# A change to a kernel

A Trainium2 kernel in raw Bass. Each change is traced through the code before it is run; then its result is given, and at the end why.

## The inputs

From the reference program:

~~~python
kernel_name = 'mk_xattn_seq_d1_seqx_r2_a89edc'
_drawn_inputs = setup_inputs
def setup_inputs(seed: int=0):
    np.random.seed(seed)
    _w = jnp.asarray
    def _rec_inputs():
        import jax
        import jax.numpy as jnp
        _rk = jax.random.key(seed)
        x = -0.0003929 + 0.9999 * jax.random.normal(jax.random.fold_in(_rk, 1), (16, 512, 512), jnp.float32)
        _lenS = 512 - jax.random.randint(jax.random.fold_in(_rk, 7), (16,), 0, max(1, 512 // 4) + 1, jnp.int32)
        _lenS2 = 512 - jax.random.randint(jax.random.fold_in(_rk, 8), (16,), 0, max(1, 512 // 4) + 1, jnp.int32)
        _ctx_1024P = jax.random.normal(jax.random.fold_in(_rk, 11), (16, 16, 512), jnp.float32)
        _ctx_1024c = jax.random.dirichlet(jax.random.fold_in(_rk, 511), 0.3 * jnp.ones((16,), jnp.float32), (16, 512))
        _ctx_1024t = jnp.einsum('bsk,bkd->bsd', _ctx_1024c, _ctx_1024P)
        _ctx_1024t = _ctx_1024t * jax.lax.rsqrt(jnp.mean(jnp.square(_ctx_1024t)) + 1e-12) * 0.953939
        ctx_1024 = 0.000227908 + 0.99994 * (_ctx_1024t + 0.3 * jax.random.normal(jax.random.fold_in(_rk, 611), (16, 512, 512), jnp.float32))
        itok_BxS_0_255 = jax.random.randint(jax.random.fold_in(_rk, 12), (16, 512), 0, 128, jnp.int32)
        return (x, ctx_1024, itok_BxS_0_255)
    x, ctx_1024, itok_BxS_0_255 = _rec_inputs()
    def _L0_xattn_setup():
        import jax, jax.numpy as jnp
        import numpy as np
        import math
        EPS_RMS = 1.1920929e-07
        EPS_DEN = 1e-06
        def rmsnorm(x, gamma):
            ms = jnp.mean(x * x, axis=-1, keepdims=True)
            return x * jax.lax.rsqrt(ms + EPS_RMS) * gamma
        key = jax.random.key(seed)
        ks = jax.random.split(key, 8)
        B, T, K, D = (4, 2048, 128, 512)
        x_tokens = jax.random.normal(ks[0], (B, T, D), dtype=jnp.float32)
        ctx = jax.random.normal(ks[1], (B, K, D), dtype=jnp.float32)
        idx = jnp.sort(jax.random.randint(ks[2], (B, T), 0, K), axis=-1)
        s = 1.0 / math.sqrt(D)
        Wq = jax.random.normal(ks[3], (D, D), dtype=jnp.float32) * s
        Wk = jax.random.normal(ks[4], (D, D), dtype=jnp.float32) * s
        Wv = jax.random.normal(ks[5], (D, D), dtype=jnp.float32) * s
        Wo = jax.random.normal(ks[6], (D, D), dtype=jnp.float32) * s
        return {'x_tokens': x_tokens, 'ctx': ctx, 'ctx_index_per_token': idx, 'gamma_q': jnp.ones((D,), jnp.float32), 'gamma_kv': jnp.ones((D,), jnp.float32), 'Wq': Wq, 'Wk': Wk, 'Wv': Wv, 'Wo': Wo}
    _L0_xattn_all = _L0_xattn_setup()
    _L0_xattn_in = {k: v for k, v in _L0_xattn_all.items() if k in ('gamma_q', 'gamma_kv', 'Wq', 'Wk', 'Wv', 'Wo')}
    del _L0_xattn_all
    return {'x': x, 'ctx_1024': ctx_1024, 'itok_BxS_0_255': itok_BxS_0_255, 'L0_xattn_gamma_q': _L0_xattn_in['gamma_q'], 'L0_xattn_gamma_kv': _L0_xattn_in['gamma_kv'], 'L0_xattn_Wq': _L0_xattn_in['Wq'], 'L0_xattn_Wk': _L0_xattn_in['Wk'], 'L0_xattn_Wv': _L0_xattn_in['Wv'], 'L0_xattn_Wo': _L0_xattn_in['Wo']}
def setup_inputs(seed=0):
    import zlib
    import numpy as np
    out = dict(_drawn_inputs(seed))
    spreads = {'L0_xattn_gamma_q': (1.0, 0.2), 'L0_xattn_gamma_kv': (1.0, 0.2)}
    factors = {}
    for name, (base, spread) in spreads.items():
        noise = np.random.default_rng([zlib.crc32(name.encode()), seed]).standard_normal(out[name].shape)
        drawn = base * np.exp(spread * noise) if base else spread * noise
        out[name] = jnp.asarray(drawn.astype(out[name].dtype))
    for name, factor in factors.items():
        out[name] = (out[name] * factor).astype(out[name].dtype)
    return out
~~~

## The kernel

This version passes the check below. Parts that the changes do not touch are left out, as marked.

~~~python
from contextlib import ExitStack
import concourse.bass as bass
from concourse import mybir
F32 = mybir.dt.float32
F32R = mybir.dt.float32r
BF16 = mybir.dt.bfloat16
I32 = mybir.dt.int32
ALU = mybir.AluOpType
ACT = mybir.ActivationFunctionType
AX = mybir.AxisListType
EPS_RMS = 1.1920929e-07
EPS_DEN = 1e-06
B, S, D, NK, NH = 16, 512, 512, 512, 16
P = 128
HD = D // NH
C = D // P
G = C
KT = NK // P
KF = P + 2
GUARD = EPS_DEN * HD
WQ, WK, WV, WO = range(4)
HI, LO = 0, 1
TERMS = ((HI, HI), (LO, HI), (HI, LO))
def xattn_program(nc, xT, cT, c128T, idx, gq, gkv, wqT, wkT, wvT, woT, outT):
# ... lines 25 to 28 left out
    with ExitStack() as ctx:
        def sb(name, shape, dt=F32, where=ctx):
            return where.enter_context(nc.sbuf_tensor(name, shape, dt))
# ... lines 32 to 36 left out
        ones = sb("ones", [P, P])
# ... lines 38 to 67 left out
        x_in = sb("x_in", [P, 2, S])
        x_hi = sb("x_hi", [P, C, S], F32R)
        x_lo = sb("x_lo", [P, C, S], F32R)
        x_sq = sb("x_sq", [P, S])
# ... lines 72 to 84 stand in the diff
        v128 = sb("v128", [P, G, B])
        weights = stage[:].rearrange("p a (b v) s -> p (a b) v s", v=2)
# ... lines 87 to 93 stand in the diff
        r = sb("r", [P, 2, S])
        on_hi_n = sb("on_hi_n", [P, C, S], F32R)
        on_lo_n = sb("on_lo_n", [P, C, S], F32R)
        res = sb("res", [P, 2, S])
        ps = ctx.enter_context(nc.psum_tensor("ps", [P, 8, 512], F32))
        w_part = (w_hi, w_lo)
# ... lines 100 to 113 left out
        x_loaded, res_loaded, stored, keys_moved = (two(n) for n in
                                                    ("x_loaded", "res_loaded", "stored", "keys_moved"))
        ctx_loaded, idx_loaded_n = one("ctx_loaded idx_loaded_n")
        s_done, av_done, last_key_done, q_done, k_done, v_done, o_done, ss_done, guard_done, v128_done = one(
            "s_done av_done last_key_done q_done k_done v_done o_done ss_done guard_done v128_done")
        m_ready, e1_ready, o_ready, acc_ready, den_step, r_ready, guard_ready, last_key_built = one(
            "m_ready e1_ready o_ready acc_ready den_step r_ready guard_ready last_key_built")
        rms_step, mask_step, k_lo_ready, q_lo_ready, out_ready, v128_ready = one(
            "rms_step mask_step k_lo_ready q_lo_ready out_ready v128_ready")
        w_ready, x_hi_ready, x_sq_ready, csq_ready, root_ready, kn_hi_ready, k_hi_ready = one(
            "w_ready x_hi_ready x_sq_ready csq_ready root_ready kn_hi_ready k_hi_ready")
        q_hi_ready, v_ready, on_hi_ready = one("q_hi_ready v_ready on_hi_ready")
        settled_count, x_lo_ready, x_sum_step, e_ready, on_ready, on_lo_ready, zeroed = one(
            "settled_count x_lo_ready x_sum_step e_ready on_ready on_lo_ready zeroed")
        CHUNK_TERMS = [(c, pw, pm) for c in range(C) for pw, pm in TERMS]
        def project(out, w, g, moving_hi, moving_lo):
            moving = (moving_hi, moving_lo)
            for n, (c, part_w, part_m) in enumerate(CHUNK_TERMS):
# ... lines 132 to 147 stand in the diff
            sp.wait_ge(k_lo_ready, c * 2 + half + 1)
            settled(sp)
            for u in range(2):
                for quad in range(4):
                    j = 2 * u + quad % 2
                    sp.dma_start(
                        keys[HD * quad:HD * (quad + 1), :].rearrange("p (g j) l k -> p g j l k", j=4)
                        [:, 2 * half:2 * half + 2, j].bitcast(F32),
# ... lines 156 to 238 stand in the diff
            if not (isinstance(b, int) and b == 0 and s == 0):
                pe.wait_ge(m_ready, b * 8 + 2 * s + u - 1)
            if u == 0:
                pe.wait_ge(q_lo_ready, b * 4 + s + 1)
                pe.wait_ge(keys_moved[s // 2], b * 128 + 128)
            for v in range(2):
                for part in (HI, LO):
                    last = nc.tensor.matmul(ps[:, 2 * u + v], keys[:, 4 * s + 2 * u + v, part, 0:P],
                                            queries[:, 2 * s + u], start=part == HI, stop=part == LO)
            last.then_inc(s_done, 1)
        def sums(pe, b, g):
            if not (isinstance(b, int) and b == 0 and g == 0):
                pe.wait_ge(o_ready, b * 4 + g)
            if g == 0:
                pe.wait_ge(v_ready, b + 1)
                if not (isinstance(b, int) and b == 0):
                    pe.wait_ge(den_step, b * 3 - 2)
            pe.wait_ge(w_ready, b * 8 + 2 * g + 2)
            for j in range(4):
                h = 4 * g + j
                nc.tensor.matmul(ps[HD * j:HD * (j + 1), AV], values[:, HD * h:HD * (h + 1)],
                                 weights[:, (2 * g + j // 2) % 4, j % 2], start=True, stop=True)
            for j in range(4):
                last = nc.tensor.matmul(ps[HD * j:HD * (j + 1), DEN], den_rows[:, g],
                                        weights[:, (2 * g + j // 2) % 4, j % 2],
                                        start=g == 0, stop=g == G - 1)
            last.then_inc(av_done, 1)
        def last_key_scores(pe, b, s):
            pe.wait_ge(last_key_built, b * 2 + s // 2 + 1)
# ... lines 268 to 390 stand in the diff
            if u == 0 and s == 0:
                dve.wait_ge(mask_step, b * 4 + 4)
            if not (isinstance(b, int) and b == 0 and s < 2):
                dve.wait_ge(av_done, b * 4 + s - 1)
            nc.vector.scalar_tensor_tensor(
                out=weights[:, (2 * s + u) % 4], in0=ps[:, 2 * u:2 * u + 2], scalar=0.0,
                in1=mask[:, par].unsqueeze(1).broadcast_to([P, 2, S]),
                op0=ALU.max, op1=ALU.mult).then_inc(m_ready, 1)
        def masked_last_key(dve, b, par, s):
            dve.wait_ge(last_key_done, b * 4 + s + 1)
# ... lines 401 to 419 stand in the diff
            else:
                dve.wait_ge(acc_ready, b * 4 + g)
# ... lines 422 to 432 stand in the diff
            if g == 0:
                dve.wait_ge(den_step, b * 3 + 3)
            if not (isinstance(b, int) and b == 0 and g < 2):
# ... lines 436 to 447 stand in the diff
                dve.wait_ge(last_key_done, c * 4 + 2 * half - 2)
            for u in range(2):
                for part in (HI, LO):
# ... lines 451 to 455 left out
                    last = nc.vector.tensor_copy(dst, src.bitcast(F32))
            last.then_inc(last_key_built, 1)
        def rms_sum(dve, k, n):
            dve.wait_ge(csq_ready, k + 1)
            if not (isinstance(k, int) and k == 0):
# ... lines 461 to 470 stand in the diff
            nc.vector.tensor_tensor(rms_t[:, 0:n], rms_r[:, 0:n], rms_r[:, 0:n], ALU.mult).then_inc(rms_step, 1)
            dve.wait_ge(rms_step, k * 8 + 4)
            nc.vector.scalar_tensor_tensor(out=rms_t[:, 0:n], in0=rms_t[:, 0:n], scalar=-0.5, in1=rms_a[:, 0:n],
                                           op0=ALU.mult, op1=ALU.mult).then_inc(rms_step, 1)
            dve.wait_ge(rms_step, k * 8 + 5)
            nc.vector.scalar_tensor_tensor(out=rms_t[:, 0:n], in0=rms_t[:, 0:n], scalar=1.5, in1=rms_r[:, 0:n],
                                           op0=ALU.add, op1=ALU.mult).then_inc(rms_step, 1)
            dve.wait_ge(rms_step, k * 8 + 6)
# ... lines 479 to 484 stand in the diff
        def keys_low(dve, c, half):
# ... lines 486 to 498 stand in the diff
            dve.wait_ge(idx_loaded_n, c * 16 + 16)
            if not (isinstance(c, int) and c == 0):
# ... lines 501 to 504 left out
            nc.vector.scalar_tensor_tensor(out=out, in0=idx_in[:], scalar=low, in1=out,
                                           op0=ALU.is_ge, op1=ALU.mult).then_inc(mask_step, 1)
        def make_mask_keys(dve, c, par):
# ... lines 508 to 595 stand in the diff
            nc.scalar.activation(w, w, ACT.Square).then_inc(w_ready, 1)
        def x_high(act, c, k):
            act.wait_ge(x_loaded[k % 2], c * 32 + 16 * (k // 2) + 16)
            if k == 0 and not (isinstance(c, int) and c == 0):
                act.wait_ge(q_done, c * 4)
            nc.scalar.activation(x_hi[:, k], x_in[:, k % 2], ACT.Copy).then_inc(x_hi_ready, 1)
        def x_square(act, c, k):
            if k == 0:
                if not (isinstance(c, int) and c == 0):
                    act.wait_ge(guard_done, c)
            elif k > 1:
                act.wait_ge(x_sum_step, c * 3 + k - 1)
            elif not (isinstance(c, int) and c == 0):
                act.wait_ge(x_sum_step, c * 3)
            nc.scalar.activation(x_sum[:] if k == 0 else x_sq[:], x_in[:, k % 2], ACT.Square)\
                .then_inc(x_sq_ready, 1)
        def ctx_square(act, k, n):
# ... lines 613 to 618 stand in the diff
            nc.scalar.activation(rms_y[:, 0:n], rms_a[:, 0:n], ACT.Sqrt).then_inc(root_ready, 1)
        def kn_high(act, k, n):
            act.wait_ge(rms_step, k * 8 + 7)
# ... lines 622 to 626 left out
            nc.scalar.activation(kn_hi[:, :, 0:n], ctx_in[:, :, 0:n], ACT.Copy).then_inc(kn_hi_ready, 1)
        def keys_high(act, c, half):
            act.wait_ge(k_done, c * 2 + half + 1)
# ... lines 630 to 690 stand in the diff
            kn_high(act, 0, B)
            for k in range(C):
                x_high(act, 0, k)
                x_square(act, 0, k)
# ... lines 695 to 706 stand in the diff
        def x_low(pool, c, k):
            pool.wait_ge(x_hi_ready, c * 4 + k + 1)
            nc.gpsimd.tensor_tensor(x_lo[:, k], x_in[:, k % 2], x_hi[:, k].bitcast(F32), ALU.subtract)\
                .then_inc(x_lo_ready, 1)
        def add_square(pool, c, k):
            pool.wait_ge(x_sq_ready, c * 4 + k + 1)
            if k > 1:
                pool.wait_ge(x_sum_step, c * 3 + k - 1)
            nc.gpsimd.tensor_tensor(x_sum[:], x_sum[:], x_sq[:], ALU.add).then_inc(x_sum_step, 1)
        def square_last_key(pool, b, s):
            pool.wait_ge(e1_ready, b * 4 + s + 1)
            nc.gpsimd.tensor_tensor(e[:, s % 2], e[:, s % 2], e[:, s % 2], ALU.mult).then_inc(e_ready, 1)
        def normalize(pool, b, g):
            pool.wait_ge(r_ready, b * 4 + g + 1)
            pool.wait_ge(o_ready, b * 4 + g + 1)
            nc.gpsimd.tensor_tensor(r[:, g % 2], o[:, g], r[:, g % 2], ALU.mult).then_inc(on_ready, 1)
        def output_low(pool, b, g):
# ... lines 724 to 746 stand in the diff
            nc.gpsimd.memset(keys[:].bitcast(F32), 0.0).then_inc(zeroed, 1)
            nc.gpsimd.memset(last_key[:].bitcast(F32), 0.0).then_inc(zeroed, 1)
            for k in range(C):
                x_low(pool, 0, k)
# ... lines 751 to 759 stand in the diff
                     + [f"{n}{t}" for t in range(KT) for n in ("below", "mask")]
                     + [n for g in range(G) for n in [f"m{g}{t}" for t in range(KT)]
                        + [f"den{g}", f"inv{g}", f"on{g}", f"on_lo{g}"]]
# ... lines 763 to 1048 left out
~~~

## The check

Each version is built for the chip and then run in the instruction-level simulator with its race detector on. The run must end, and the outputs must be finite and agree with the reference within bounds. A version can fail by a data race, a semaphore race, a deadlock, NaN or inf, wrong values, a read of memory that it has not written, or a refusal by the build. The simulator fills memory that was never written with NaN and refuses most reads of bytes that still belong to an earlier tile.

## Change 1, to the kernel above

~~~diff
--- before.py
+++ after.py
@@ -72,13 +72,13 @@
         x_sum = sb("x_sum", [P, S])
         queries = sb("queries", [P, 2 * G, S], F32R)
         ctx_in = sb("ctx_in", [P, C, KF])
-        csq = sb("csq", [P, C, KF])
         csum = sb("csum", [P, KF])
         rms_a, rms_r, rms_t = (sb(f"rms_{n}", [P, KF]) for n in "art")
         rms_y = csum
         kn_hi = sb("kn_hi", [P, C, KF], F32R)
         kn_lo = sb("kn_lo", [P, C, KF], F32R)
         k_parts = sb("k_parts", [P, G, 2, KF], F32R)
+        csq = k_parts[:, :, 0].bitcast(F32)
         keys = sb("keys", [P, NH, 2, KF], F32R)
         last_key = sb("last_key", [P, 2 * G, 2, P], F32R)
         values = sb("values", [P, D])
@@ -87,7 +87,7 @@
         idx_in = sb("idx_in", [P, S], I32)
         mask = sb("mask", [P, 2, S], BF16)
         mask_last = sb("mask_last", [P, S], BF16)
-        guard = sb("guard", [P, S])
+        guard = sb("guard", [P, 2, S])
         e = sb("e", [P, 2, S])
         o = sb("o", [P, G, S])
         den = sb("den", [P, S])
@@ -132,16 +132,21 @@
                 last = nc.tensor.matmul(out, w_part[part_w][:, w, c, g * P:(g + 1) * P], moving[part_m][:, c],
                                         start=n == 0, stop=n == len(CHUNK_TERMS) - 1)
             return last
-        BANK = (6, 7)
+        Q_BANK, K_BANK, O_BANK, LAST_KEY_BANK = (6, 7, 6, 6), (6, 7), (6, 7, 6, 7), (6, 6, 7, 7)
+        V_BANK, RMS_BANK, GUARD_BANK, V128_BANK = 7, 7, 6, 6
         AV, DEN = 4, 5
         def batches(eng, step):
-            step(eng, 0, 0, False, True)
-            step(eng, 1, 1, True, True)
+            step(eng, 0, 0)
+            step(eng, 1, 1)
             with eng.Fori(0, (B - 4) // 2) as k:
-                step(eng, k * 2 + 2, 0, True, True)
-                step(eng, k * 2 + 3, 1, True, True)
-            step(eng, B - 2, 0, True, True)
-            step(eng, B - 1, 1, True, False)
+                step(eng, k * 2 + 2, 0)
+                step(eng, k * 2 + 3, 1)
+            step(eng, B - 2, 0)
+            step(eng, B - 1, 1)
+        def has_before(b, n):
+            return not isinstance(b, int) or b - n >= 0
+        def has_after(b, n):
+            return not isinstance(b, int) or b + n < B
         def settled(eng):
             eng.sem_inc(settled_count, 1)
         def move_keys(sp, c, half):
@@ -156,83 +161,90 @@
                         k_parts[HD * j:HD * (j + 1), 2 * half:2 * half + 2].bitcast(F32)).then_inc(keys_moved[half], 16)
         def load_x(sp, c, k):
             sp.dma_start(x_in[:, k % 2], x_dram[bass.ds(c, 1), :, k].squeeze(0)).then_inc(x_loaded[k % 2], 16)
-        def load_ctx_idx(sp, c):
+        def load_ctx(sp, c):
             sp.dma_start(ctx_in[:], c_dram[bass.ds(c, 1), :, :, 0:KF].squeeze(0)).then_inc(ctx_loaded, 16)
+        def load_idx(sp, c):
             sp.dma_start(idx_in[:], idx[bass.ds(c, 1)].partition_broadcast(P).squeeze(1))\
                 .then_inc(idx_loaded_n, 16)
         def load_residual(sp, b, g):
-            if g >= 2:
-                sp.wait_ge(stored[g % 2], b * 32 + 16)
+            if g >= 2 or has_before(b, 1):
+                sp.wait_ge(stored[g % 2], b * 32 + 16 * (g // 2))
                 settled(sp)
             sp.dma_start(res[:, g % 2], x_dram[bass.ds(b, 1), :, g].squeeze(0)).then_inc(res_loaded[g % 2], 16)
         def store_output(sp, b, g):
             sp.wait_ge(out_ready, b * 4 + g + 1)
             settled(sp)
             sp.dma_start(out_dram[bass.ds(b, 1), :, g].squeeze(0), res[:, g % 2]).then_inc(stored[g % 2], 16)
-        def sync_step(sp, b, par, has_prev, has_next):
+        def load_x_when_free(sp, c, k, n):
+            sp.wait_ge(x_lo_ready, n + 1)
+            settled(sp)
+            sp.wait_ge(x_sq_ready, n + 1)
+            settled(sp)
+            load_x(sp, c, k)
+        def store_and_load_residuals(sp, b):
+            for g in range(2):
+                store_output(sp, b, g)
+                load_residual(sp, b, g + 2)
+        def sync_step(sp, b, par):
             c = b + 1
-            if has_next:
-                sp.wait_ge(rms_step, c * 8 + 8)
+            if has_after(b, 1):
+                for k in range(2, 4):
+                    load_x_when_free(sp, c, k, c * 4 + k - 2)
+            if has_before(b, 2):
+                for g in range(2, 4):
+                    store_output(sp, b - 2, g)
+            if has_before(b, 1):
+                for g in range(2):
+                    load_residual(sp, b - 1, g)
+            if has_after(b, 2):
+                for k in range(2):
+                    load_x_when_free(sp, c + 1, k, c * 4 + k + 2)
+                sp.wait_ge(rms_step, c * 8 + 16)
                 settled(sp)
-                sp.wait_ge(mask_step, c * 4)
-                settled(sp)
-                load_ctx_idx(sp, c)
-                for k in range(2):
-                    sp.wait_ge(x_lo_ready, b * 4 + k + 3)
-                    settled(sp)
-                    sp.wait_ge(x_sq_ready, b * 4 + k + 3)
-                    settled(sp)
-                    load_x(sp, c, k)
-            if has_prev:
-                load_residual(sp, b - 1, 0)
-                load_residual(sp, b - 1, 1)
-            if has_next:
-                for k in range(2, 4):
-                    sp.wait_ge(x_lo_ready, c * 4 + k - 1)
-                    settled(sp)
-                    sp.wait_ge(x_sq_ready, c * 4 + k - 1)
-                    settled(sp)
-                    load_x(sp, c, k)
+                load_ctx(sp, c + 1)
+            if has_after(b, 1):
                 sp.wait_ge(s_done, b * 8 + 4)
                 settled(sp)
                 sp.wait_ge(last_key_built, b * 2 + 1)
                 settled(sp)
                 move_keys(sp, c, 0)
-            if has_prev:
-                for g in range(4):
-                    store_output(sp, b - 1, g)
-                    if g < 2:
-                        load_residual(sp, b - 1, g + 2)
-            if has_next:
                 sp.wait_ge(s_done, b * 8 + 8)
                 settled(sp)
                 sp.wait_ge(last_key_built, b * 2 + 2)
                 settled(sp)
                 move_keys(sp, c, 1)
-            if has_prev:
-                for i in range(2):
-                    sp.wait_ge(stored[i], b * 32)
-                    settled(sp)
+            if has_after(b, 2):
+                sp.wait_ge(mask_step, c * 4 + 4)
+                settled(sp)
+                load_idx(sp, c + 1)
+            if has_before(b, 1):
+                store_and_load_residuals(sp, b - 1)
         def narrow_sync(sp):
             sp.dma_start(ctx_in[:, :, 0:B], c128T.rearrange("(c p) b -> p c b", p=P)).then_inc(ctx_loaded, 16)
             for k in range(2):
                 load_x(sp, 0, k)
+            load_idx(sp, 0)
             sp.wait_ge(rms_step, 8)
-            load_ctx_idx(sp, 0)
+            load_ctx(sp, 0)
             for k in range(2, 4):
-                sp.wait_ge(x_lo_ready, k - 1)
-                sp.wait_ge(x_sq_ready, k - 1)
-                load_x(sp, 0, k)
+                load_x_when_free(sp, 0, k, k - 2)
+            for k in range(2):
+                load_x_when_free(sp, 1, k, k + 2)
+            sp.wait_ge(rms_step, 16)
+            load_ctx(sp, 1)
             sp.wait_ge(zeroed, 2)
             for half in range(2):
                 move_keys(sp, 0, half)
+            sp.wait_ge(mask_step, 4)
+            load_idx(sp, 1)
             batches(sp, sync_step)
+            for g in range(2, 4):
+                store_output(sp, B - 2, g)
             for g in range(2):
                 load_residual(sp, B - 1, g)
-            for g in range(4):
+            store_and_load_residuals(sp, B - 1)
+            for g in range(2, 4):
                 store_output(sp, B - 1, g)
-                if g < 2:
-                    load_residual(sp, B - 1, g + 2)
             for i in range(2):
                 sp.wait_ge(stored[i], 32 * B)
         def scores(pe, b, s, u):
@@ -268,123 +280,132 @@
             n = 0
             for u in range(2):
                 for part in (HI, LO):
-                    last = nc.tensor.matmul(ps[:, BANK[int(s > 0)]], last_key[:, 2 * s + u, part],
+                    last = nc.tensor.matmul(ps[:, LAST_KEY_BANK[s]], last_key[:, 2 * s + u, part],
                                             queries[:, 2 * s + u], start=n == 0, stop=n == 3)
                     n += 1
             last.then_inc(last_key_done, 1)
-        def pe_queries(pe, c, g, bank):
+        def pe_queries(pe, c, g):
             if g == 0:
                 pe.wait_ge(x_lo_ready, c * 4 + 4)
-            project(ps[:, BANK[bank]], WQ, g, x_hi, x_lo).then_inc(q_done, 1)
-        def pe_keys(pe, c, half, bank):
+            project(ps[:, Q_BANK[g]], WQ, g, x_hi, x_lo).then_inc(q_done, 1)
+        def pe_keys(pe, c, half):
             for gi in range(2):
-                last = project(ps[:, BANK[bank], 256 * gi:256 * gi + KF], WK, 2 * half + gi, kn_hi, kn_lo)
+                last = project(ps[:, K_BANK[half], 256 * gi:256 * gi + KF], WK, 2 * half + gi, kn_hi, kn_lo)
             last.then_inc(k_done, 1)
-        def pe_output(pe, b, g, bank):
-            project(ps[:, BANK[bank]], WO, g, on_hi_n, on_lo_n).then_inc(o_done, 1)
-        def pe_rms(pe, k, n, bank):
+        def pe_values(pe):
+            for n, (ch, part_w, part_k) in enumerate(CHUNK_TERMS):
+                last = nc.tensor.matmul(ps[:, V_BANK], (kn_hi, kn_lo)[part_k][:, ch, 0:P],
+                                        w_part[part_w][:, WV, ch], start=n == 0, stop=n == len(CHUNK_TERMS) - 1)
+            last.then_inc(v_done, 1)
+        def pe_output(pe, b, g):
+            project(ps[:, O_BANK[g]], WO, g, on_hi_n, on_lo_n).then_inc(o_done, 1)
+        def pe_rms(pe, k, n):
             pe.wait_ge(rms_step, k * 8 + 1)
-            nc.tensor.matmul(ps[:, BANK[bank], 0:n], ones[:], csum[:, 0:n], start=True, stop=True)\
+            nc.tensor.matmul(ps[:, RMS_BANK, 0:n], ones[:], csum[:, 0:n], start=True, stop=True)\
                 .then_inc(ss_done, 1)
-        def pe_step(pe, b, par, has_prev, has_next):
+        def pe_guard(pe, c):
+            pe.wait_ge(x_sum_step, c * 3 + 3)
+            nc.tensor.matmul(ps[:, GUARD_BANK], ones[:], x_sum[:], start=True, stop=True).then_inc(guard_done, 1)
+        def pe_step(pe, b, par):
             c = b + 1
             scores(pe, b, 0, 0)
             scores(pe, b, 0, 1)
+            if has_before(b, 1):
+                sums(pe, b - 1, 3)
             pe.wait_ge(q_lo_ready, b * 4 + 4)
-            pe.wait_ge(x_sum_step, b * 3 + 3)
-            nc.tensor.matmul(ps[:, BANK[1]], ones[:], x_sum[:], start=True, stop=True).then_inc(guard_done, 1)
-            if has_prev:
-                sums(pe, b - 1, 3)
             last_key_scores(pe, b, 0)
-            pe.wait_ge(e1_ready, b * 4 + 1)
-            for n, (ch, part_w, part_k) in enumerate(CHUNK_TERMS):
-                last = nc.tensor.matmul(ps[:, BANK[0]], (kn_hi, kn_lo)[part_k][:, ch, 0:P],
-                                        w_part[part_w][:, WV, ch], start=n == 0, stop=n == len(CHUNK_TERMS) - 1)
-            last.then_inc(v_done, 1)
+            if has_before(b, 2):
+                pe.wait_ge(out_ready, b * 4 - 6)
+            elif has_before(b, 1):
+                pe.wait_ge(e1_ready, b * 4)
+            pe_values(pe)
+            if has_before(b, 2):
+                pe.wait_ge(e1_ready, b * 4 + 1)
+                pe_output(pe, b - 2, 2)
+                pe.wait_ge(v_ready, b + 1)
+                pe_output(pe, b - 2, 3)
             scores(pe, b, 1, 0)
             scores(pe, b, 1, 1)
             sums(pe, b, 0)
-            pe.wait_ge(guard_ready, b + 1)
+            if has_before(b, 2):
+                pe.wait_ge(out_ready, b * 4 - 5)
+            else:
+                pe.wait_ge(e1_ready, b * 4 + 1)
             last_key_scores(pe, b, 1)
-            if has_next:
-                pe.wait_ge(v_ready, b + 1)
-                pe_rms(pe, c + 1, KF, 0)
+            if has_before(b, 2):
+                pe.wait_ge(out_ready, b * 4 - 4)
+            if has_after(b, 1):
+                pe_rms(pe, c + 1, KF)
                 pe.wait_ge(e1_ready, b * 4 + 2)
-                pe_queries(pe, c, 0, 1)
+                pe_queries(pe, c, 0)
                 pe.wait_ge(rms_step, c * 8 + 10)
-                pe_queries(pe, c, 1, 0)
+                pe_queries(pe, c, 1)
+                pe.wait_ge(q_lo_ready, c * 4 + 1)
+                pe_guard(pe, c)
             scores(pe, b, 2, 0)
             scores(pe, b, 2, 1)
             sums(pe, b, 1)
-            if has_next:
-                pe.wait_ge(q_lo_ready, c * 4 + 1)
-            else:
-                pe.wait_ge(e1_ready, b * 4 + 2)
+            if has_after(b, 1):
+                pe.wait_ge(q_lo_ready, c * 4 + 2)
             last_key_scores(pe, b, 2)
-            if has_next:
-                pe.wait_ge(q_lo_ready, c * 4 + 2)
+            if has_after(b, 1):
+                pe.wait_ge(guard_ready, c + 1)
                 pe.wait_ge(rms_step, c * 8 + 16)
-                pe_keys(pe, c, 0, 0)
+                pe_keys(pe, c, 0)
                 pe.wait_ge(e1_ready, b * 4 + 3)
-                pe_keys(pe, c, 1, 1)
+                pe_keys(pe, c, 1)
                 pe.wait_ge(k_lo_ready, c * 2 + 1)
-                pe_queries(pe, c, 2, 0)
-            if has_prev:
-                pe.wait_ge(on_lo_ready, b * 4)
-                if has_next:
-                    pe.wait_ge(k_lo_ready, c * 2 + 2)
-                else:
-                    pe.wait_ge(e1_ready, b * 4 + 3)
-                pe_output(pe, b - 1, 0, 1)
-                if has_next:
-                    pe.wait_ge(q_lo_ready, c * 4 + 3)
-                else:
-                    pe.wait_ge(v_ready, b + 1)
-                pe_output(pe, b - 1, 1, 0)
+                pe_queries(pe, c, 2)
             scores(pe, b, 3, 0)
             scores(pe, b, 3, 1)
             sums(pe, b, 2)
-            if has_prev:
-                pe.wait_ge(out_ready, b * 4 - 3)
+            if has_after(b, 1):
+                pe.wait_ge(k_lo_ready, c * 2 + 2)
             else:
-                pe.wait_ge(k_lo_ready, c * 2 + 2)
+                pe.wait_ge(e1_ready, b * 4 + 3)
             last_key_scores(pe, b, 3)
-            if has_prev:
-                pe.wait_ge(out_ready, b * 4 - 2)
-                pe_output(pe, b - 1, 2, 0)
+            if has_before(b, 1):
+                pe.wait_ge(on_lo_ready, b * 4)
+                if has_after(b, 1):
+                    pe.wait_ge(q_lo_ready, c * 4 + 3)
+                pe_output(pe, b - 1, 0)
                 pe.wait_ge(e1_ready, b * 4 + 4)
-                pe_output(pe, b - 1, 3, 1)
-            if has_next:
-                if has_prev:
-                    pe.wait_ge(out_ready, b * 4 - 1)
+                pe_output(pe, b - 1, 1)
+            if has_after(b, 1):
+                if has_before(b, 1):
+                    pe.wait_ge(out_ready, b * 4 - 3)
                 else:
                     pe.wait_ge(q_lo_ready, c * 4 + 3)
-                pe_queries(pe, c, 3, 0)
+                pe_queries(pe, c, 3)
         def narrow_pe(pe):
-            pe_rms(pe, 0, B, 0)
+            pe_rms(pe, 0, B)
             pe.wait_ge(rms_step, 8)
             for g in range(G):
-                last = project(ps[:, BANK[1], B * g:B * (g + 1)], WV, g, kn_hi[:, :, 0:B], kn_lo[:, :, 0:B])
+                last = project(ps[:, V128_BANK, B * g:B * (g + 1)], WV, g, kn_hi[:, :, 0:B], kn_lo[:, :, 0:B])
             last.then_inc(v128_done, 1)
-            pe_rms(pe, 1, KF, 0)
+            pe_rms(pe, 1, KF)
             pe.wait_ge(v128_ready, 1)
-            pe_queries(pe, 0, 0, 1)
+            pe_queries(pe, 0, 0)
             pe.wait_ge(rms_step, 10)
-            pe_queries(pe, 0, 1, 0)
+            pe_queries(pe, 0, 1)
+            pe.wait_ge(q_lo_ready, 1)
+            pe_guard(pe, 0)
             pe.wait_ge(rms_step, 16)
+            pe.wait_ge(guard_ready, 1)
+            pe_keys(pe, 0, 0)
             pe.wait_ge(q_lo_ready, 2)
-            pe_keys(pe, 0, 0, 0)
-            pe_keys(pe, 0, 1, 1)
+            pe_keys(pe, 0, 1)
             pe.wait_ge(k_lo_ready, 1)
-            pe_queries(pe, 0, 2, 0)
+            pe_queries(pe, 0, 2)
             pe.wait_ge(q_lo_ready, 3)
-            pe_queries(pe, 0, 3, 0)
+            pe_queries(pe, 0, 3)
             batches(pe, pe_step)
             sums(pe, B - 1, 3)
-            pe.wait_ge(on_lo_ready, 4 * B)
-            for g in range(G):
-                pe.wait_ge(out_ready, 4 * B - 4 + max(g - 1, 0))
-                pe_output(pe, B - 1, g, 1 - g % 2)
+            for b, g in ((B - 2, 2), (B - 2, 3), (B - 1, 0), (B - 1, 1), (B - 1, 2), (B - 1, 3)):
+                if b == B - 1 and g == 0:
+                    pe.wait_ge(on_lo_ready, 4 * B)
+                pe.wait_ge(out_ready, b * 4 + g - 1)
+                pe_output(pe, b, g)
         def masked_scores(dve, b, par, s, u):
             n = b * 8 + 2 * s + u
             dve.wait_ge(s_done, n + 1)
@@ -401,19 +422,19 @@
             if not (isinstance(b, int) and b == 0 and s < 2):
                 dve.wait_ge(acc_ready, b * 4 + s - 1)
             nc.vector.scalar_tensor_tensor(
-                out=e[:, s % 2], in0=ps[:, BANK[int(s > 0)]], scalar=0.0, in1=mask_last[:],
+                out=e[:, s % 2], in0=ps[:, LAST_KEY_BANK[s]], scalar=0.0, in1=mask_last[:],
                 op0=ALU.max, op1=ALU.mult).then_inc(e1_ready, 1)
         def add_last_key(dve, b, g):
             dve.wait_ge(av_done, b * 4 + g + 1)
             dve.wait_ge(e_ready, b * 4 + g + 1)
-            first = isinstance(b, int) and b == 0
-            if not first:
+            if has_before(b, 1):
                 dve.wait_ge(on_ready, b * 4 + g - 3)
             nc.vector.scalar_tensor_tensor(
                 out=o[:, g], in0=e[:, g % 2], scalar=v128[:, g, bass.ds(b, 1)], in1=ps[:, AV],
                 op0=ALU.mult, op1=ALU.add).then_inc(o_ready, 1)
+        def count_last_key(dve, b, g):
             if g == 0:
-                if not first:
+                if has_before(b, 1):
                     dve.wait_ge(r_ready, b * 4)
                 nc.vector.tensor_scalar(den[:], e[:, g % 2], den_sel[:, HD * g:HD * g + 1], None, ALU.mult)\
                     .then_inc(acc_ready, 1)
@@ -422,11 +443,12 @@
                 nc.vector.scalar_tensor_tensor(
                     out=den[:], in0=e[:, g % 2], scalar=den_sel[:, HD * g:HD * g + 1], in1=den[:],
                     op0=ALU.mult, op1=ALU.add).then_inc(acc_ready, 1)
-        def denominators(dve, b):
+        def denominators(dve, b, par):
             dve.wait_ge(acc_ready, b * 4 + 4)
             nc.vector.tensor_tensor(den[:], ps[:, DEN], den[:], ALU.add).then_inc(den_step, 1)
             dve.wait_ge(den_step, b * 3 + 1)
-            nc.vector.tensor_tensor(den[:], den[:], guard[:], ALU.max).then_inc(den_step, 1)
+            nc.vector.tensor_tensor(den[:], den[:], guard[:, par], ALU.max).then_inc(den_step, 1)
+        def invert_denominators(dve, b):
             dve.wait_ge(den_step, b * 3 + 2)
             nc.vector.reciprocal(den[:], den[:]).then_inc(den_step, 1)
         def spread(dve, b, g):
@@ -436,12 +458,12 @@
                 dve.wait_ge(on_lo_ready, b * 4 + g - 1)
             settled(dve)
             nc.vector.stream_shuffle(r[:, g % 2], den[:], [8 * g] * HD).then_inc(r_ready, 1)
-        def dve_guard(dve, b):
-            dve.wait_ge(guard_done, b + 1)
-            if not (isinstance(b, int) and b == 0):
-                dve.wait_ge(den_step, b * 3 - 1)
-            nc.vector.tensor_scalar(guard[:], ps[:, BANK[1]], GUARD / D, GUARD * EPS_RMS, ALU.mult, ALU.add)\
-                .then_inc(guard_ready, 1)
+        def dve_guard(dve, c, par):
+            dve.wait_ge(guard_done, c + 1)
+            if has_before(c, 2):
+                dve.wait_ge(den_step, c * 3 - 4)
+            nc.vector.tensor_scalar(guard[:, par], ps[:, GUARD_BANK], GUARD / D, GUARD * EPS_RMS,
+                                    ALU.mult, ALU.add).then_inc(guard_ready, 1)
         def build_last_key(dve, c, half):
             dve.wait_ge(keys_moved[half], c * 128 + 128)
             if not (isinstance(c, int) and c == 0):
@@ -461,10 +483,11 @@
                 dve.wait_ge(rms_step, k * 8)
             nc.vector.tensor_reduce(csum[:, 0:n], csq[:, :, 0:n].rearrange("p c k -> p k c"),
                                     axis=AX.X, op=ALU.add).then_inc(rms_step, 1)
+        def rms_mean(dve, k, n):
+            dve.wait_ge(ss_done, k + 1)
+            nc.vector.tensor_scalar(rms_a[:, 0:n], ps[:, RMS_BANK, 0:n], 1.0 / D, EPS_RMS, ALU.mult, ALU.add)\
+                .then_inc(rms_step, 1)
         def rms_scale(dve, k, n):
-            dve.wait_ge(ss_done, k + 1)
-            nc.vector.tensor_scalar(rms_a[:, 0:n], ps[:, BANK[0], 0:n], 1.0 / D, EPS_RMS, ALU.mult, ALU.add)\
-                .then_inc(rms_step, 1)
             dve.wait_ge(root_ready, k + 1)
             nc.vector.reciprocal(rms_r[:, 0:n], rms_y[:, 0:n]).then_inc(rms_step, 1)
             dve.wait_ge(rms_step, k * 8 + 3)
@@ -479,6 +502,7 @@
             nc.vector.tensor_tensor(ctx_in[:, :, 0:n], ctx_in[:, :, 0:n],
                                     rms_t[:, 0:n].unsqueeze(1).broadcast_to([P, C, n]), ALU.mult)\
                 .then_inc(rms_step, 1)
+        def kn_low(dve, k, n):
             dve.wait_ge(kn_hi_ready, k + 1)
             nc.vector.tensor_tensor(kn_lo[:, :, 0:n], ctx_in[:, :, 0:n], kn_hi[:, :, 0:n].bitcast(F32),
                                     ALU.subtract).then_inc(rms_step, 1)
@@ -486,13 +510,13 @@
             dve.wait_ge(k_hi_ready, c * 2 + half + 1)
             nc.vector.tensor_tensor(
                 k_parts[:, 2 * half:2 * half + 2, LO],
-                ps[:, BANK[half]].rearrange("p (g k) -> p g k", g=2)[:, :, 0:KF],
+                ps[:, K_BANK[half]].rearrange("p (g k) -> p g k", g=2)[:, :, 0:KF],
                 k_parts[:, 2 * half:2 * half + 2, HI].bitcast(F32), ALU.subtract).then_inc(k_lo_ready, 1)
-        def queries_low(dve, c, g, bank):
+        def queries_low(dve, c, g):
             dve.wait_ge(q_hi_ready, c * 4 + g + 1)
             for u in range(2):
                 at, to = slice(64 * u, 64 * u + 64), slice(64 - 64 * u, 128 - 64 * u)
-                last = nc.vector.tensor_tensor(queries[to, 2 * g + u], ps[at, BANK[bank]],
+                last = nc.vector.tensor_tensor(queries[to, 2 * g + u], ps[at, Q_BANK[g]],
                                                queries[at, 2 * g + u].bitcast(F32), ALU.subtract)
             last.then_inc(q_lo_ready, 1)
         def make_mask(dve, c, out, n, low, high):
@@ -508,88 +532,110 @@
             make_mask(dve, c, mask[:, par], 0, low_high[:, 0, 0:1], low_high[:, 1, 0:1])
         def make_mask_last(dve, c):
             make_mask(dve, c, mask_last[:], 1, float(P - 1), float(P + 1))
-        def add_residual(dve, b, g, bank):
+        def add_residual(dve, b, g):
             dve.wait_ge(o_done, b * 4 + g + 1)
             dve.wait_ge(res_loaded[g % 2], b * 32 + 16 * (g // 2) + 16)
-            nc.vector.tensor_tensor(res[:, g % 2], ps[:, BANK[bank]], res[:, g % 2], ALU.add).then_inc(out_ready, 1)
-        def dve_step(dve, b, par, has_prev, has_next):
+            nc.vector.tensor_tensor(res[:, g % 2], ps[:, O_BANK[g]], res[:, g % 2], ALU.add).then_inc(out_ready, 1)
+        def dve_step(dve, b, par):
             c = b + 1
             masked_scores(dve, b, par, 0, 0)
+            queries_low(dve, b, 3)
             masked_scores(dve, b, par, 0, 1)
-            if has_prev:
+            if has_before(b, 1):
                 add_last_key(dve, b - 1, 3)
-                denominators(dve, b - 1)
-            dve_guard(dve, b)
+                count_last_key(dve, b - 1, 3)
             masked_last_key(dve, b, par, 0)
+            if has_before(b, 1):
+                denominators(dve, b - 1, 1 - par)
+            if has_after(b, 1):
+                rms_sum(dve, c + 1, KF)
             build_last_key(dve, b, 1)
-            if has_next:
-                rms_sum(dve, c + 1, KF)
+            if has_before(b, 1):
+                invert_denominators(dve, b - 1)
+                spread(dve, b - 1, 0)
+            if has_before(b, 2):
+                add_residual(dve, b - 2, 2)
+            if has_before(b, 1):
+                spread(dve, b - 1, 1)
+            if has_before(b, 2):
+                add_residual(dve, b - 2, 3)
             masked_scores(dve, b, par, 1, 0)
             masked_scores(dve, b, par, 1, 1)
+            add_last_key(dve, b, 0)
             masked_last_key(dve, b, par, 1)
-            if has_next:
+            if has_after(b, 1):
+                rms_mean(dve, c + 1, KF)
+            if has_before(b, 1):
+                spread(dve, b - 1, 2)
+            if has_after(b, 1):
                 rms_scale(dve, c + 1, KF)
-            if has_prev:
-                spread(dve, b - 1, 0)
-                spread(dve, b - 1, 1)
-            if has_next:
-                queries_low(dve, c, 0, 1)
-                queries_low(dve, c, 1, 0)
-            if has_prev:
-                spread(dve, b - 1, 2)
+            if has_before(b, 1):
                 spread(dve, b - 1, 3)
-            add_last_key(dve, b, 0)
+            if has_after(b, 1):
+                kn_low(dve, c + 1, KF)
+                queries_low(dve, c, 0)
+                queries_low(dve, c, 1)
+                dve_guard(dve, c, 1 - par)
+            count_last_key(dve, b, 0)
             masked_scores(dve, b, par, 2, 0)
             masked_scores(dve, b, par, 2, 1)
+            add_last_key(dve, b, 1)
+            count_last_key(dve, b, 1)
             masked_last_key(dve, b, par, 2)
-            add_last_key(dve, b, 1)
-            if has_next:
+            if has_after(b, 1):
                 keys_low(dve, c, 0)
+                make_mask_keys(dve, c, 1 - par)
                 keys_low(dve, c, 1)
-                queries_low(dve, c, 2, 0)
-                make_mask_keys(dve, c, 1 - par)
-            if has_prev:
-                add_residual(dve, b - 1, 0, 1)
-                add_residual(dve, b - 1, 1, 0)
+                queries_low(dve, c, 2)
             masked_scores(dve, b, par, 3, 0)
             masked_scores(dve, b, par, 3, 1)
+            add_last_key(dve, b, 2)
+            count_last_key(dve, b, 2)
             masked_last_key(dve, b, par, 3)
-            add_last_key(dve, b, 2)
-            if has_prev:
-                add_residual(dve, b - 1, 2, 0)
-                add_residual(dve, b - 1, 3, 1)
-            if has_next:
+            if has_after(b, 1):
                 make_mask_last(dve, c)
-                queries_low(dve, c, 3, 0)
                 build_last_key(dve, c, 0)
+            if has_before(b, 1):
+                add_residual(dve, b - 1, 0)
+                add_residual(dve, b - 1, 1)
         def narrow_dve(dve):
             dve.wait_ge(wlo_ready, 4)
             rms_sum(dve, 0, B)
+            rms_mean(dve, 0, B)
             rms_scale(dve, 0, B)
+            kn_low(dve, 0, B)
             dve.wait_ge(v128_done, 1)
-            nc.vector.tensor_copy(v128[:], ps[:, BANK[1], 0:G * B].rearrange("p (g b) -> p g b", g=G))\
+            nc.vector.tensor_copy(v128[:], ps[:, V128_BANK, 0:G * B].rearrange("p (g b) -> p g b", g=G))\
                 .then_inc(v128_ready, 1)
             dve.wait_ge(v128_ready, 1)
             dve.wait_ge(low_high_ready, 1)
             dve.wait_ge(den_sel_ready, 1)
             rms_sum(dve, 1, KF)
+            rms_mean(dve, 1, KF)
             rms_scale(dve, 1, KF)
+            kn_low(dve, 1, KF)
             make_mask_keys(dve, 0, 0)
             make_mask_last(dve, 0)
-            queries_low(dve, 0, 0, 1)
-            queries_low(dve, 0, 1, 0)
+            queries_low(dve, 0, 0)
+            queries_low(dve, 0, 1)
+            dve_guard(dve, 0, 0)
             keys_low(dve, 0, 0)
             keys_low(dve, 0, 1)
-            queries_low(dve, 0, 2, 0)
-            queries_low(dve, 0, 3, 0)
+            queries_low(dve, 0, 2)
             build_last_key(dve, 0, 0)
             batches(dve, dve_step)
             add_last_key(dve, B - 1, 3)
-            denominators(dve, B - 1)
-            for g in range(G):
-                spread(dve, B - 1, g)
-            for g in range(G):
-                add_residual(dve, B - 1, g, 1 - g % 2)
+            count_last_key(dve, B - 1, 3)
+            denominators(dve, B - 1, 1)
+            invert_denominators(dve, B - 1)
+            spread(dve, B - 1, 0)
+            spread(dve, B - 1, 1)
+            add_residual(dve, B - 2, 2)
+            add_residual(dve, B - 2, 3)
+            spread(dve, B - 1, 2)
+            spread(dve, B - 1, 3)
+            for g in range(G):
+                add_residual(dve, B - 1, g)
         def square_weights(act, b, s, u):
             act.wait_ge(m_ready, b * 8 + 2 * s + u + 1)
             w = weights[:, (2 * s + u) % 4]
@@ -613,6 +659,9 @@
             act.wait_ge(ctx_loaded, k * 16 + 16)
             if not (isinstance(k, int) and k == 0):
                 act.wait_ge(rms_step, k * 8 - 7)
+            if not (isinstance(k, int) and k < 2):
+                for half in range(2):
+                    act.wait_ge(keys_moved[half], k * 128 - 128)
             nc.scalar.activation(csq[:, :, 0:n], ctx_in[:, :, 0:n], ACT.Square).then_inc(csq_ready, 1)
         def root(act, k, n):
             act.wait_ge(rms_step, k * 8 + 2)
@@ -630,61 +679,62 @@
             if not (isinstance(c, int) and c == 0):
                 act.wait_ge(keys_moved[half], c * 128)
             nc.scalar.activation(k_parts[:, 2 * half:2 * half + 2, HI],
-                                 ps[:, BANK[half]].rearrange("p (g k) -> p g k", g=2)[:, :, 0:KF],
+                                 ps[:, K_BANK[half]].rearrange("p (g k) -> p g k", g=2)[:, :, 0:KF],
                                  ACT.Copy).then_inc(k_hi_ready, 1)
-        def queries_high(act, c, g, bank):
+        def queries_high(act, c, g):
             act.wait_ge(q_done, c * 4 + g + 1)
             for u in range(2):
                 at = slice(64 * u, 64 * u + 64)
-                last = nc.scalar.activation(queries[at, 2 * g + u], ps[at, BANK[bank]], ACT.Copy)
+                last = nc.scalar.activation(queries[at, 2 * g + u], ps[at, Q_BANK[g]], ACT.Copy)
             last.then_inc(q_hi_ready, 1)
         def values_out(act, b):
             act.wait_ge(v_done, b + 1)
-            nc.scalar.activation(values[:], ps[:, BANK[0]], ACT.Copy).then_inc(v_ready, 1)
+            nc.scalar.activation(values[:], ps[:, V_BANK], ACT.Copy).then_inc(v_ready, 1)
         def output_high(act, b, g):
             act.wait_ge(on_ready, b * 4 + g + 1)
             if g == 0 and not (isinstance(b, int) and b == 0):
                 act.wait_ge(o_done, b * 4)
             nc.scalar.activation(on_hi_n[:, g], r[:, g % 2], ACT.Copy).then_inc(on_hi_ready, 1)
-        def act_step(act, b, par, has_prev, has_next):
+        def act_step(act, b, par):
             c = b + 1
             square_weights(act, b, 0, 0)
             square_weights(act, b, 0, 1)
-            if has_next:
+            if has_after(b, 1):
                 ctx_square(act, c + 1, KF)
-                x_high(act, c, 0)
-                x_high(act, c, 1)
-                x_square(act, c, 0)
-                x_square(act, c, 1)
+                for k in range(2):
+                    x_high(act, c, k)
+                for k in range(2):
+                    x_square(act, c, k)
             values_out(act, b)
-            if has_next:
-                x_high(act, c, 2)
-                x_square(act, c, 2)
-                x_high(act, c, 3)
-                x_square(act, c, 3)
+            if has_after(b, 1):
+                for k in range(2, 4):
+                    x_high(act, c, k)
+                    x_square(act, c, k)
+            if has_before(b, 1):
+                output_high(act, b - 1, 0)
+                output_high(act, b - 1, 1)
             square_weights(act, b, 1, 0)
             square_weights(act, b, 1, 1)
-            if has_next:
+            if has_after(b, 1):
                 root(act, c + 1, KF)
                 kn_high(act, c + 1, KF)
-                queries_high(act, c, 0, 1)
-            if has_prev:
-                output_high(act, b - 1, 0)
-            if has_next:
-                queries_high(act, c, 1, 0)
-            if has_prev:
-                for g in range(1, G):
-                    output_high(act, b - 1, g)
+                queries_high(act, c, 0)
+            if has_before(b, 1):
+                output_high(act, b - 1, 2)
+            if has_after(b, 1):
+                queries_high(act, c, 1)
+            if has_before(b, 1):
+                output_high(act, b - 1, 3)
             square_weights(act, b, 2, 0)
             square_weights(act, b, 2, 1)
-            if has_next:
+            if has_after(b, 1):
                 keys_high(act, c, 0)
                 keys_high(act, c, 1)
-                queries_high(act, c, 2, 0)
+                queries_high(act, c, 2)
             square_weights(act, b, 3, 0)
             square_weights(act, b, 3, 1)
-            if has_next:
-                queries_high(act, c, 3, 0)
+            if has_after(b, 1):
+                queries_high(act, c, 3)
         def narrow_act(act):
             ctx_square(act, 0, B)
             root(act, 0, B)
@@ -695,12 +745,12 @@
             ctx_square(act, 1, KF)
             root(act, 1, KF)
             kn_high(act, 1, KF)
-            queries_high(act, 0, 0, 1)
-            queries_high(act, 0, 1, 0)
+            queries_high(act, 0, 0)
+            queries_high(act, 0, 1)
             keys_high(act, 0, 0)
             keys_high(act, 0, 1)
-            queries_high(act, 0, 2, 0)
-            queries_high(act, 0, 3, 0)
+            queries_high(act, 0, 2)
+            queries_high(act, 0, 3)
             batches(act, act_step)
             for g in range(G):
                 output_high(act, B - 1, g)
@@ -724,23 +774,27 @@
             pool.wait_ge(on_hi_ready, b * 4 + g + 1)
             nc.gpsimd.tensor_tensor(on_lo_n[:, g], r[:, g % 2], on_hi_n[:, g].bitcast(F32), ALU.subtract)\
                 .then_inc(on_lo_ready, 1)
-        def pool_step(pool, b, par, has_prev, has_next):
+        def normalize_groups(pool, b, groups):
+            for g in groups:
+                normalize(pool, b, g)
+            for g in groups:
+                output_low(pool, b, g)
+        def pool_step(pool, b, par):
             c = b + 1
-            if has_next:
+            if has_after(b, 1):
                 x_low(pool, c, 0)
                 x_low(pool, c, 1)
+            square_last_key(pool, b, 0)
+            if has_after(b, 1):
                 add_square(pool, c, 1)
-            square_last_key(pool, b, 0)
-            if has_next:
-                x_low(pool, c, 2)
-                add_square(pool, c, 2)
-                x_low(pool, c, 3)
-                add_square(pool, c, 3)
+                for k in range(2, 4):
+                    x_low(pool, c, k)
+                    add_square(pool, c, k)
+            if has_before(b, 1):
+                normalize_groups(pool, b - 1, (0, 1))
             square_last_key(pool, b, 1)
-            if has_prev:
-                for g in range(G):
-                    normalize(pool, b - 1, g)
-                    output_low(pool, b - 1, g)
+            if has_before(b, 1):
+                normalize_groups(pool, b - 1, (2, 3))
             square_last_key(pool, b, 2)
             square_last_key(pool, b, 3)
         def narrow_pool(pool):
@@ -751,9 +805,8 @@
                 if k:
                     add_square(pool, 0, k)
             batches(pool, pool_step)
-            for g in range(G):
-                normalize(pool, B - 1, g)
-                output_low(pool, B - 1, g)
+            normalize_groups(pool, B - 1, (0, 1))
+            normalize_groups(pool, B - 1, (2, 3))
         DVE_STEPS = (["x_lo", "x_sq", "x_sum", "guard"] + [f"q{g}" for g in range(G)]
                      + ["c_sq", "c_sum", "rms_a", "rms_r", "rms_t", "rms_u", "rms_inv", "kn", "kn_lo"]
                      + [f"k{g}" for g in range(G)] + [f"v{t}" for t in range(KT)]
~~~

### Trace

Step 1. Hunks in order.
- `csq` becomes `k_parts[:, :, 0].bitcast(F32)`; `guard` becomes `[P, 2, S]`.
- `BANK` is replaced by per-use tables: Q (6,7,6,6), K (6,7), O (6,7,6,7), last key (6,6,7,7), V and RMS 7, GUARD and V128 6. `has_before`/`has_after` replace the flags.
- SP: x, context and index loads run a batch earlier; stores of groups 2 and 3 move to the next step; `load_residual` gains a `stored` wait.
- PE: guard moves to the step before; outputs 2 and 3 move one step later; the waits change.
- DVE: `count_last_key`, `invert_denominators`, `rms_mean`, `kn_low` are split out and reordered; `queries_low(b, 3)` opens the step.
- ACT: `ctx_square` waits on `keys_moved`; `output_high` is reordered. Pool: normalize in pairs.

Step 2. Space and form. `csq` gave back 4·130·4 = 2080 B; `guard` adds 2048 B. The total shrinks by 32 B. The view is [P, 4, 130] fp32 with unit inner step, in SBUF, written by ACT and read by DVE: legal operands.

Step 3. Can `csq` destroy keys not yet moved? In step b, `ctx_square` has k = b+2 and waits for both `keys_moved` ≥ k·128-128 = (b+1)·128. Each half-move is 8 DMAs of 16, so this means batches 0..b moved in full. For b=0: 128, from `narrow_sync`; b=13: 1792; b=14: 1920. k = 0 and 1 run before any `keys_high`. `keys_low` also reads the HI half, but `move_keys` waits `k_lo_ready` first, so the chain covers it.

Step 4. Can `keys_high(c)` overwrite squares still being summed? It waits `k_done`, and PE issues `pe_keys(c)` after `rms_step` ≥ c·8+16, the last step of k = c+1. The sum is step 1 of that k. Ordered.

Step 5. Banks 6 and 7 in the prologue. RMS 0 is on 7, V128 on 6 after `rms_step` 8, RMS 1 on 7. Queries 0 on 6 wait `v128_ready`; queries 1 on 7 wait `rms_step` 10. Guard 0 on 6 waits `q_lo_ready` 1; keys 0 on 6 wait `guard_ready` 1; keys 1 on 7 wait `q_lo_ready` 2. Queries 2 on 6 wait `k_lo_ready` 1, queries 3 on 6 wait `q_lo_ready` 3.

Step 6. Step 0 has no wait directly before `pe_values` on bank 7, last filled by keys 1. Is `keys_low(0, 1)` finished? PE has passed `q_lo_ready` ≥ 4, whose increment comes from `queries_low(0, 3)`, later on DVE than `keys_low(0, 1)`. The skill's VectorE page puts DRAIN between a DVE op and the next and the PSUM page calls the queue strict FIFO, so the earlier PSUM read is over; ACT's read precedes through `k_hi_ready`. No collision.

Step 7. Rest of step 0: RMS 2 on 7 follows `v_ready` 1 in `sums(b, 0)`; queries(1,0) on 6 wait `e1_ready` 2; queries(1,1) on 7 wait `rms_step` 18; guard on 6 waits `q_lo_ready` 5; last key 2 on 7 waits `q_lo_ready` 6; keys wait `guard_ready` 2 and `e1_ready` 3; last key 3 on 7 waits `k_lo_ready` 4; queries(1,3) on 6 wait `q_lo_ready` 7.

Step 8. Middle, b=2. Last key 0 on 6 follows `q_lo_ready` 12. Values on 7 wait `out_ready` 2, output(0,1). Output(0,2) on 6 waits `e1_ready` 9; output(0,3) on 7 waits `v_ready` 3. Last key 1 on 6 waits `out_ready` 3; RMS on 7 waits 4. Later, output(1,0) on 6 waits `q_lo_ready` 15, output(1,1) on 7 waits `e1_ready` 12, queries(3,3) on 6 wait `out_ready` 5. For b=1, values wait `e1_ready` 4, the last key 3 of batch 0, also bank 7. Every reader is named.

Step 9. b=15 and tail. Last key 2 on 7 is behind `out_ready` 56; last key 3 waits `e1_ready` 63; output(14,0) on 6 is behind that too. Tail waits are 57, 58, 59, 60, 61, 62, each the reader of the same bank two outputs back.

Step 10. Does delaying outputs endanger `on_hi_n`? `output_high(b-1, 0)` waits `o_done` ≥ (b-1)·4, which includes output(b-2,3), the last read of the old chunks. `output_low` follows `on_hi_ready`.
A cycle here? Output(b-2,3) needs `v_ready` b+1, and `values_out(b)` is before `output_high` on ACT. In the tail, `o_done` 60 needs only `out_ready` 58, from step 15. It runs through.

Step 11. Guard parity. `dve_guard(c, 1 - par)` writes batch c's slot after `den_step` ≥ c·3-4, the max of batch c-2. `denominators(b-1, 1 - par)` reads the parity of b-1; tail batch 15 uses slot 1. `x_sum` is rewritten only after `guard_done` ≥ c; PE reads it after `x_sum_step` c·3+3.

Step 12. `e` and `den`. `count_last_key(b, 0)` now follows `masked_last_key(b, 1)`, which writes `e[1]`, while the count reads `e[0]`. The next write of `e[0]` waits `acc_ready` b·4+1. `den` restarts after `r_ready` b·4, all four shuffles, and `sums(b, 0)` on DEN waits `den_step` b·3-2. `values` is rewritten after v_done, with `sums(b-1, 3)` ahead of it on PE. `queries` of group g are overwritten only after `q_done` of a matmul issued behind that group's last-key matmul.

Step 13. SP. For b=2: x(3,2..3) wait x counts 13 and 14; stores (0,2),(0,3); residual (1,0) waits `stored` ≥ 32, met by (0,0) and (0,2). x(4,0) waits 15; context batch 4 (k=5) waits `rms_step` 40, the end of k=4. Index 4 waits `mask_step` 16. The loop ends at b=13, loading batch 15; context loads number 17, matching 272 for k=16. Each semaphore has one transfer, or one group of eight awaited in full, in flight.

Step 14. Deadlock search in step b. SP's first blocking store, (b-2,2), needs `add_residual(b-2, 2)`, whose residual was loaded at the end of SP step b-1. `load_ctx` needs `kn_low`; before it DVE needs spreads 2 and 3, so `on_lo_ready` of groups 0 and 1, so ACT's `output_high(b-1, 0/1)`, placed before weights 1. Pool reaches that pair after `add_square` 3, fed by the x loads that open SP's step. `build_last_key(c, 0)` needs move 0, after `s_done` b·8+4, and its release does not wait for output residuals. `spread(b-1, 2)` precedes ACT's `output_high(b-1, 2)`. No loop closes.

Step 15. Left-out lines: part of `kn_high`, `make_mask` and `spread` waits. They are unchanged; `values_out(b)` precedes `kn_high` on ACT, so kn is not overwritten early by the new order. Whether an omitted line still names `BANK` cannot be seen.

Step 16. Forecast: the bank sweep, buffer reuse and wait graph all close. The riskiest new access is the square written into `k_parts`, closed by `act.wait_ge(keys_moved[half], k * 128 - 128)` and, on the far side, by `pe.wait_ge(rms_step, c * 8 + 16)`. A pass is expected; the remaining risk is an overlooked ordering in the large reshuffle.

Verdict before the run: it passes the check (chance of passing: 84 in 100).

### Result

The version passed the check.

## Why change 1 passed

A near version deadlocked:

~~~text
DeadlockException: Deadlock detected!
simulate(): machine quiescent with 8 timeline(s) still parked — deadlock:
  Core 0: DVE waits for an instruction of its own.
  The program has branches, so an instruction said to be still to come may never run.
  Core 0: DVE is stuck at I-2129 (TensorScalarPtr, kernel.py:439): r_ready (Sem146) is 2 and must be >= 4. DVE I-2137 (StreamShuffle, kernel.py:460) would add 1, but comes 5 instructions after this wait, on the same engine; 21 more instructions would add to it.
[cut]
~~~

From that version to this one:

~~~diff
--- before.py
+++ after.py
@@ -428,12 +428,12 @@
             dve.wait_ge(av_done, b * 4 + g + 1)
             dve.wait_ge(e_ready, b * 4 + g + 1)
-            first = isinstance(b, int) and b == 0
-            if not first:
+            if has_before(b, 1):
                 dve.wait_ge(on_ready, b * 4 + g - 3)
             nc.vector.scalar_tensor_tensor(
                 out=o[:, g], in0=e[:, g % 2], scalar=v128[:, g, bass.ds(b, 1)], in1=ps[:, AV],
                 op0=ALU.mult, op1=ALU.add).then_inc(o_ready, 1)
+        def count_last_key(dve, b, g):
             if g == 0:
-                if not first:
+                if has_before(b, 1):
                     dve.wait_ge(r_ready, b * 4)
                 nc.vector.tensor_scalar(den[:], e[:, g % 2], den_sel[:, HD * g:HD * g + 1], None, ALU.mult)\
@@ -544,4 +544,5 @@
             if has_before(b, 1):
                 add_last_key(dve, b - 1, 3)
+                count_last_key(dve, b - 1, 3)
             masked_last_key(dve, b, par, 0)
             if has_before(b, 1):
@@ -576,7 +577,9 @@
                 queries_low(dve, c, 1)
                 dve_guard(dve, c, 1 - par)
+            count_last_key(dve, b, 0)
             masked_scores(dve, b, par, 2, 0)
             masked_scores(dve, b, par, 2, 1)
             add_last_key(dve, b, 1)
+            count_last_key(dve, b, 1)
             masked_last_key(dve, b, par, 2)
             if has_after(b, 1):
@@ -588,4 +591,5 @@
             masked_scores(dve, b, par, 3, 1)
             add_last_key(dve, b, 2)
+            count_last_key(dve, b, 2)
             masked_last_key(dve, b, par, 3)
             if has_after(b, 1):
@@ -622,4 +626,5 @@
             batches(dve, dve_step)
             add_last_key(dve, B - 1, 3)
+            count_last_key(dve, B - 1, 3)
             denominators(dve, B - 1, 1)
             invert_denominators(dve, B - 1)
~~~

The easiest place to break is DVE's own order in `dve_step`. The first accumulation of batch b rewrites `den` and waits for all four shuffles of the batch before: `dve.wait_ge(r_ready, b * 4)`. Only `spread` raises `r_ready`, once per group, on that same engine.

`add_last_key(dve, b, 0)` now stands after `spread(dve, b - 1, 0)` and `spread(dve, b - 1, 1)`, but before the spreads of groups 2 and 3. In the near version the accumulation and its wait sat inside `add_last_key`. In batch 1 DVE therefore waited for 4 with only two shuffles behind it. That is the message: `r_ready` "is 2 and must be >= 4", and the next StreamShuffle, I-2137, "comes 5 instructions after this wait, on the same engine".

The passing version splits off `count_last_key` and calls `count_last_key(dve, b, 0)` after both later spreads. For b = 1 the count is then 4. The `o[:, g]` update stays early. The delayed count still reads intact data: `masked_last_key(b, 1)` writes `e[1]`, and the next write of `e[0]` waits for `acc_ready` b·4+1.

The deciding rule comes from the code and the message: a wait cannot be met by an increment that is issued later on the same in-order queue.

On a chip. No chip run of this version is shown, and a pass in the simulator leaves that open.

The trace in hindsight. The forecast was right, but no step tests the place where the near version died. Step 12 has the true wait, "`den` restarts after `r_ready` b·4, all four shuffles", without checking that all four `spread` calls precede `count_last_key(dve, b, 0)` on DVE. Step 14 says "No loop closes" and leaves this wait out of its walk; the claim is true here.

False, step 15: "part of `kn_high`, `make_mask` and `spread` waits" are left out. The kernel and the diff together print `spread` whole.

False, step 14: the release of move 0 "does not wait for output residuals". From b = 2 on, SP issues `move_keys(sp, c, 0)` after `store_output(sp, b - 2, g)` for groups 2 and 3, and these wait for `out_ready` from `add_residual`. No loop follows, because `add_residual(dve, b - 2, 2)` and `add_residual(dve, b - 2, 3)` stand before `build_last_key(dve, c, 0)` on DVE.

Inexact, step 1: `masked_scores(dve, b, par, 0, 0)` opens the DVE step and `queries_low(dve, b, 3)` is second. Of the x loads, only chunks 0 and 1 move a batch earlier.

The bank counts of steps 5 to 9 and the key-move counts of step 3 recount correctly. The result settles step 15's open doubt about a leftover `BANK`. Steps 15 and 16 rest partly on unseen lines.

To carry over. When a change moves a helper earlier on an engine, take each wait inside it and count how many of the needed increments that same engine has issued by then. A wait on the full previous batch must stand after the last of them.
